# Vision transformer block with cosine-query attention and top-two routed experts

A Trainium2 kernel in raw Bass, and a series of changes to it. Each change is traced through the code, then its result is given.

Patch embedding, attention and routing run over five tiles of 117 tokens, and a step loop of three steps per chunk then runs the experts over 128-row chunks. Expert weights arrive as 64 pieces through seven stage slots: SyncE loads a slot, ScalarE casts it into `hi_w` and raises `hi_done`, and GpSimd, or VectorE for pieces 60 to 63, subtracts to fill `lo_w` and raises `split_pool` or `split_vec`. SyncE reloads a slot only after the rest of the piece seven earlier, and TensorE waits for all eight pieces of an expert before using it. GpSimd interleaves these rests with scattering rows and with adding finished chunks into the output. Every engine runs its own stream in the printed order, and only counted semaphores order one engine against another.

## The inputs

The reference program's inputs, by name, type and shape:

~~~text
x: float32 [64, 4, 96, 96]
L0_tok_ln1_g: float32 [4096]
L0_tok_ln1_b: float32 [4096]
L0_tok_W_proj: float32 [4096, 192]
L0_tok_b_proj: float32 [192]
L0_tok_ln2_g: float32 [192]
L0_tok_ln2_b: float32 [192]
L0_attn_theta: float32 [96]
L0_attn_W_combine: float32 [192, 96]
L0_ffn_router_w: float32 [8, 192]
L0_ffn_Wg: float32 [8, 768, 192]
L0_ffn_Wu: float32 [8, 768, 192]
L0_ffn_Wd: float32 [8, 192, 768]
~~~

## The kernel

This version passes the check below. Parts that the changes do not touch are left out, as marked.

~~~python
import math
from contextlib import ExitStack
import concourse.bass as bass
from concourse import mybir
def vit_tower(nc, x, ln1_g, ln1_b, w_proj, b_proj, ln2_g, ln2_b, theta, w_comb, router,
              w_exp, out, slot_x):
    f32 = mybir.dt.float32
    f16 = mybir.dt.float16
    bf16 = mybir.dt.bfloat16
    i32 = mybir.dt.int32
    u32 = mybir.dt.uint32
    ALU = mybir.AluOpType
    ACT = mybir.ActivationFunctionType
    AX = mybir.AxisListType.X
    TILES, P, KT, TOKX = x.shape
    TOK = TOKX - 1
    ONE_Q = TOK // 32 * 32
    D = w_proj.shape[1]
    D2 = D - P
    KD = KT * P
    SEQ = 9
    IMGS = TOK // SEQ
    SPARE = 128
    NTOK = out.shape[0] - SPARE
    LAST = NTOK - (TILES - 1) * TOK
    Q = theta.shape[0]
    HEADS = 12
    DK = Q // HEADS
    HB = 4
    HA = HEADS // HB
    DX = DK + 1
    E, _, EW = w_exp.shape
    HID = 768
    W2 = 2 * HID
    BLK = 256
    STEPS = HID // BLK
    HT = BLK // P
    CHUNK = P
    MORE = (2 * NTOK - 1) // CHUNK
    CHUNKS = E + MORE
    ROW = D + (P - D2) + 2
    NP = 8
    PW = EW // NP
    STAGES = 7
    GROUPS = [(0, 3), (3, 5)]
    GN = 3
    VEC_TILES = (1, 2, 4)
    EPS = 1e-5
    BIG = 512.0
    MAGIC = 1.5 * 2.0 ** 23
    TURN = 2 * math.pi
    ROOT_SEED = float(0x5F1FFFF9)
    ROOT = ((0.703952253, 0.703952253 * 2.38924456), (0.50000016, 1.50000048))
    EARLY = 4
    YB = 4
    PB = 4
    VEC_PIECES = (60, 61, 62, 63)
    def on_pool(n):
        return n not in VEC_PIECES
    def splits_of(n, pool):
        return sum(on_pool(i) == pool for i in range(n + 1))
    def splits(n):
        return splits_of(n, on_pool(n))
    def spread(ap, dim, n):
        shape = list(ap.shape)
        shape[dim] = n
        return ap.broadcast_to(shape)
    ctx = ExitStack()
    with ctx:
        def sb(name, shape, dt=f32):
            return ctx.enter_context(nc.sbuf_tensor(name, shape, dt))
        def sem(name):
            return ctx.enter_context(nc.semaphore(name))
# ... lines 74 to 82 left out
        GS = 4
        NG = KT // GS
# ... lines 85 to 88 left out
        def carve(size, dt=f32):
            nonlocal at
            at += size
            assert at <= E * EW
            return flat[:, at - size:at].bitcast(dt)
# ... lines 94 to 144 left out
        QP = TILES * HEADS * 32
        QT = GN * HA * TOK
        XN = 2 * GN * TOK
        LATER = 4 * ROW + 3 * CHUNK + 6 * BLK + YB * D
        SHARED = max(QP + QT + XN, LATER)
# ... lines 150 to 153 left out
        PRB = HB * HA * TOK
# ... lines 155 to 175 left out
        HALF = E // 2
# ... lines 177 to 190 left out
        def reuse_shared(words, dt=f32):
            nonlocal at2
            at2 += words
            assert at2 <= SHARED
            return shared[:, at2 - words:at2].bitcast(dt)
# ... lines 196 to 205 left out
        PARTS = 2 * D
# ... lines 207 to 210 left out
        def picks(c):
            return picks3[:, c % PB] if c % PB < 3 else picks1
        BANK = 512
        ps = ctx.enter_context(nc.psum_tensor("ps", [P, 8 * BANK], f32))
        def pcol(b, off, n, rows=P):
            return ps[0:rows, b * BANK + off:b * BANK + off + n]
        Y_BANKS = (3, 6)
        GROUP_AT = (0, 2 * BANK)
        SPARE_AT = (BANK + 256, 2 * BANK + 456)
        XN_AT = ((3 * BANK, 4 * BANK), (5 * BANK, 5 * BANK + 2 * TOK))
        TURN_BANK = (7, 0, 1, 2, 2)
        HOME = (0, 1, 7, 2, 7)
        def group_of(t):
            return 0 if t < GROUPS[0][1] else 1
        def logit_at(t):
            return (3 if t < GROUPS[0][1] else 5) * BANK + BANK - TILES * E + t * E
        def emb_at(t):
            g = group_of(t)
            return GROUP_AT[g] + (t - GROUPS[g][0]) * 256
        def ssq_at(t):
            return (7 if t < GROUPS[0][1] else 2) * BANK + 500 + t
        def in_group(g, off, n, rows):
            return ps[0:rows, GROUP_AT[g] + off:GROUP_AT[g] + off + n]
        def in_bank(g, off, width, n):
            return ps[0:TOK, GROUP_AT[g]:GROUP_AT[g] + n * 256].rearrange("p (t c) -> p t c", c=256)[:, :, off:off + width]
        def scratch(g, n, off=0):
            return ps[0:TOK, SPARE_AT[g] + off:SPARE_AT[g] + off + n]
# ... lines 238 to 313 left out
        N_CONSTS = 7 * 16
        KC = KT // 4
        NSTEP = CHUNKS * STEPS
        def vec_ssq(t):
            return t in VEC_TILES
        def tiles_before(t):
            return sum(vec_ssq(i) == vec_ssq(t) for i in range(t))
        def wait_added(eng, t, j):
            if t < 0 or j < 1:
                return
            eng.wait_ge(sq_used_vec if vec_ssq(t) else sq_used_pool, (NG - 1) * tiles_before(t) + j)
        def wait_x(eng, t, j):
            if t == 0:
                eng.wait_ge(x0_in[j], 16)
            else:
                eng.wait_ge(x_in[t % 2], 16 * ((t + 1) // 2))
        def wait_split(eng, n):
            for pool in (True, False):
                if count := splits_of(n, pool):
                    eng.wait_ge(split_pool if pool else split_vec, count)
        def wait_rows(eng, c):
            d = c - E
            eng.wait_ge(xc_in[d % 4], 16 * (d // 4 + 1))
        def take_rest(eng, ops, n):
            e, j = divmod(n, NP)
            to = 2 * e * EW + j * PW
            eng.wait_ge(hi_done, n + 1)
            ops.tensor_tensor(lo_w[:, to + EW:to + EW + PW], stage[:, n % STAGES, :], hi_w[:, to:to + PW],
                              ALU.subtract).then_inc(split_pool if on_pool(n) else split_vec, 1)
        block = ctx.enter_context(nc.Block())
        @block.sync
        def _(sp):
            def load_pieces(n0, n1):
                for n in range(n0, n1):
                    e, j = divmod(n, NP)
                    k = n % STAGES
                    if n >= STAGES:
                        sp.wait_ge(split_pool if on_pool(n - STAGES) else split_vec, splits(n - STAGES))
                    sp.dma_start(stage[:, k, :], w_exp[e, :, j * PW:(j + 1) * PW]).then_inc(stage_in[k], 16)
            sp.dma_start(gcol[:, :], ln1_g).then_inc(gain_in, 16)
            wsrc = w_proj.rearrange("(p k) d -> p k d", p=P)
            for j in range(4):
                ks = slice(j * KC, (j + 1) * KC)
                sp.dma_start(wraw[:, ks, :], wsrc[:, ks, :]).then_inc(w_in[j], 16)
                sp.dma_start(xbuf[:, 0, ks, :], x[0, :, ks, :]).then_inc(x0_in[j], 16)
            sp.dma_start(bcol[:, :], ln1_b).then_inc(bias_in, 16)
            sp.dma_start(xbuf[:, 1], x[1]).then_inc(x_in[1], 16)
            for dst, src in ((theta_b, theta), (ln2g_b, ln2_g), (ln2b_b, ln2_b), (bproj_b, b_proj)):
                sp.dma_start(dst[:, :], spread(src.rearrange("(o n) -> o n", o=1), 0, P)).then_inc(consts_in, 16)
            sp.dma_start(wcomb[:, :], w_comb).then_inc(consts_in, 16)
            sp.dma_start(rt1[:, :], router[0:P, :]).then_inc(consts_in, 16)
            sp.dma_start(rt2[:, :], router[P:D, :]).then_inc(consts_in, 16)
            load_pieces(0, STAGES)
            sp.wait_ge(pool_consts, 1)
            slots = slot_x.rearrange("(c p) w -> p c w", p=CHUNK)[:, E:CHUNKS, :]
            sp.dma_start(slots[:, :, 0:ROW], spread(blank[:, :].rearrange("p (o w) -> p o w", o=1), 1, MORE)).then_inc(blank_out, 16)
            sp.dma_start(out[NTOK:NTOK + SPARE, :], blank[0:SPARE, 0:D]).then_inc(blank_out, 16)
            load_pieces(STAGES, 2 * STAGES)
            sp.wait_ge(blank_out, 32)
            sp.dma_start(slots[:, :, ROW - 2:ROW - 1].bitcast(i32), spare_row[:, :].rearrange("p (c o) -> p c o", o=1),
                         allow_slow_non_contiguous=True).then_inc(blank_out, 16)
            load_pieces(2 * STAGES, 46)
            sp.wait_ge(h1_kept, len(GROUPS))
            for a, n, rows in ((0, TILES - 1, TOK), (TILES - 1, 1, LAST)):
                sp.dma_start(out[a * TOK:a * TOK + n * rows, :].rearrange("(t p) d -> p t d", p=rows),
                             h1[0:rows, a:a + n, :]).then_inc(out_base, 16)
            load_pieces(46, NP * E)
            sp.wait_ge(scattered, 16 * 2 * TILES)
            for c in range(E, CHUNKS):
                d = c - E
                if d >= 4:
                    sp.wait_ge(y_out[(c - 4) % YB], 16 * ((c - 4) // YB + 1))
                sp.dma_start(xc[:, d % 4, :], slot_x[c * CHUNK:(c + 1) * CHUNK, :]).then_inc(xc_in[d % 4], 16)
            for j in range(YB):
                sp.wait_ge(y_out[j], 16 * (CHUNKS // YB))
        @block.gpsimd
        def _(pool):
            steps = [0]
            def link(ins):
                steps[0] += 1
                ins.then_inc(pchain, 1)
                pool.wait_ge(pchain, steps[0])
# ... lines 396 to 405 left out
            g.memset(blank[:, :], 0.0)
            g.memset(ones_b[:, :], 1.0)
            g.memset(qp[:, :, :, :], 1.0)
            g.memset(cum[:, :, :], 0.0)
# ... lines 410 to 420 left out
            def square_adds(t):
# ... lines 422 to 426 left out
                g.tensor_tensor(acc[:, 0:2], acc[:, 0:2], acc[:, 2:4], ALU.add).then_inc(ssq_ready_pool, 1)
            def rests(n0, n1):
                for n in range(n0, n1):
                    if on_pool(n):
                        take_rest(pool, g, n)
            def low_parts(gr):
                t0, t1 = GROUPS[gr]
                pool.wait_ge(parts_high, gr + 1)
                g.tensor_tensor(parts[0:TOK, t0:t1, D:P + P], xs[0:TOK, t0:t1, 0, P:D], parts[0:TOK, t0:t1, P:D], ALU.subtract)
                g.tensor_tensor(parts[0:TOK, t0:t1, P + P:], xs[0:TOK, t0:t1, 0, 0:P], parts[0:TOK, t0:t1, 0:P],
                                ALU.subtract).then_inc(parts_ready, 1)
            square_adds(0)
            rests(0, 10)
            square_adds(3)
            for t in range(TILES):
                for k in range(2):
                    g.iota(xs[:, t, k, ROW - 2:ROW - 1].bitcast(i32), pattern=[[0, 1]], base=t * TOK, channel_multiplier=1)
            rests(10, 36)
            low_parts(0)
            rests(36, 38)
            low_parts(1)
            rests(38, 40)
            pool.wait_ge(hot_ready, len(GROUPS))
            g.tensor_tensor(gap[0:TOK, :], top[0:TOK, :, 1], top[0:TOK, :, 0], ALU.subtract).then_inc(gap_ready, 1)
            pool.wait_ge(place_ready, 1)
            g.tensor_tensor(meta[0:TOK, :, :, 0], spread(row_no[0:TOK, :].rearrange("p (t o) -> p t o", o=1), 2, E),
                            place[0:TOK, 0:TILES, :], ALU.subtract)
            pool.wait_ge(share_ready, 1)
            link(g.tensor_tensor(wsel[0:TOK, 1, :], wsel[0:TOK, 0, :], gexp[0:TOK, :], ALU.mult))
            for k in range(2):
                last = g.tensor_tensor(wboth[0:TOK, k], hot[0:TOK, k], spread(wsel[0:TOK, k, :].rearrange("p (t o) -> p t o", o=1), 2, E), ALU.mult)
            link(last)
            link(g.tensor_tensor(wboth[0:TOK, 2], wboth[0:TOK, 0], wboth[0:TOK, 1], ALU.add))
            link(g.tensor_copy(meta[0:TOK, :, :, 1], wboth[0:TOK, 2]))
            link(g.tensor_tensor(wboth[0:TOK, 0], wboth[0:TOK, 2], meta[0:TOK, :, :, 1], ALU.subtract))
            g.tensor_scalar(meta[0:TOK, :, :, 2], wboth[0:TOK, 0], 4096.0, None, ALU.mult).then_inc(meta_ready, 1)
            def over(w):
                return spread(w.rearrange("p (o e) -> p o e", o=1), 1, TILES)
            link(g.tensor_scalar(full[:, :], place[:, TILES, :], 1.0 / CHUNK, -1.0 / CHUNK - 0.5 + 0.5 / CHUNK, ALU.mult, ALU.add))
            link(g.tensor_scalar(full[:, :], full[:, :], MAGIC, None, ALU.add))
            more, ends = cum[:, 0, HALF:], cum[:, 1, HALF:]
            link(g.tensor_scalar(base[:, :], full[:, :], MAGIC, 0.0, ALU.subtract, ALU.max))
            link(g.tensor_copy(more, base[:, :]))
            link(g.tensor_tensor(ends, more, cum[:, 0, HALF - 1:HALF - 1 + E], ALU.add))
            link(g.tensor_tensor(more, ends, cum[:, 1, HALF - 2:HALF - 2 + E], ALU.add))
            link(g.tensor_tensor(ends, more, cum[:, 0, HALF - 4:HALF - 4 + E], ALU.add))
            g.tensor_tensor(cmp[:, :, :], c_iota[:, :, :], spread(cum[:, 1:2, HALF:], 1, MORE), ALU.subtract)
            link(g.tensor_tensor(base[:, :], ends, base[:, :], ALU.subtract))
            g.tensor_scalar(cmp[:, :, :], cmp[:, :, :], 0.0, None, ALU.is_ge)
# ... lines 476 to 481 left out
            link(g.tensor_tensor(posm[0:TOK, 0], posm[0:TOK, 0], over(base[0:TOK, :]), ALU.mult))
            g.tensor_scalar(cexp[:, :], cexp[:, :], float(E - 1), None, ALU.min)
            link(g.tensor_tensor(posm[0:TOK, 1], place[0:TOK, 0:TILES, :], over(home[0:TOK, :]), ALU.add))
            g.tensor_tensor(cexp[:, :], cexp[:, :], pow8[:, :], ALU.mult)
# ... lines 486 to 500 left out
            def scatter_rows(n0, n1):
                for n in range(n0, n1):
                    t, k = divmod(n, 2)
                    rows = TOK if t < TILES - 1 else LAST
                    pool.indirect_dma_start(
                        out=slot_x, out_offset=bass.IndirectOffsetOnAxis(ap=posi[0:rows, k, t:t + 1], axis=0),
                        in_=xs[0:rows, t, k, :], in_offset=None).then_inc(scattered, 16)
            def add_out(c):
                pool.wait_ge(y_ready, c + 1)
                if c < E:
                    rows = slot_row[:, c:c + 1]
                else:
                    wait_rows(pool, c)
                    rows = xc[:, (c - E) % 4, ROW - 2:ROW - 1].bitcast(u32)
                if c:
                    pool.wait_ge(y_out[(c - 1) % YB], 16 * ((c - 1) // YB + 1))
                pool.indirect_dma_start(
                    out=out, out_offset=bass.IndirectOffsetOnAxis(ap=rows, axis=0),
                    in_=yc[:, c % YB, :], in_offset=None, compute_op=ALU.add).then_inc(y_out[c % YB], 16)
            pool.wait_ge(blank_out, 48)
            pool.wait_ge(xs_ready, len(GROUPS))
            pool.wait_ge(out_base, 32)
            rests(40, 48)
            add_out(0)
            rests(48, 50)
            scatter_rows(0, 2)
            add_out(1)
            rests(50, 52)
            scatter_rows(2, 4)
            add_out(2)
            rests(52, 54)
            scatter_rows(4, 7)
            add_out(3)
            rests(54, 56)
            scatter_rows(7, 10)
            rests(56, 60)
            add_out(4)
            for c in range(5, CHUNKS):
                add_out(c)
        @block.scalar
        def _(sc):
            a = nc.scalar
            def squares(t, j0, j1):
                for j in range(j0, j1):
                    wait_x(sc, t, j * GS // KC)
                    if j == 0 and t >= 2:
                        sc.wait_ge(ssq_done, t - 1)
                    if j > 2:
                        wait_added(sc, t, j - 2)
                    elif j > 0:
                        wait_added(sc, t - 1, j + NG - 3)
                    dst = ssq[:, t % 2] if j == 0 else sq[:, ((NG - 1) * t + j) % 2]
                    a.activation(dst, xbuf[:, t % 2, j * GS:(j + 1) * GS, 0:TOK], ACT.Square).then_inc(sq_ready, 1)
            def high_parts(n0, n1):
                for n in range(n0, n1):
                    e, j = divmod(n, NP)
                    to = 2 * e * EW + j * PW
                    if n == NP * 2:
                        sc.wait_ge(csum_ready, 1)
                    if n == NP * EARLY:
                        sc.wait_ge(tok_done, TILES)
                        sc.wait_ge(ssq_done, TILES)
                        sc.wait_ge(blank_out, 48)
                        sc.wait_ge(vec_consts, 1)
                    sc.wait_ge(stage_in[n % STAGES], 16 * (n // STAGES + 1))
                    a.copy(hi_w[:, to:to + PW], stage[:, n % STAGES, :]).then_inc(hi_done, 1)
            def load_x(t):
                sc.wait_ge(tok_done, t - 1)
                sc.wait_ge(sq_ready, NG * (t - 1))
                sc.dma_start(xbuf[:, t % 2], x[t]).then_inc(x_in[t % 2], 16)
            def cosine(n, dst, left, turned):
                sc.wait_ge(left_ready, n + 1)
                a.activation(turned, left, ACT.Abs).then_inc(abs_ready, 1)
                sc.wait_ge(abs_ready, n + 1)
                a.activation(dst, turned, ACT.Sin, bias=halfpi[0:TOK, 0:1], scale=-TURN).then_inc(cos_ready, 1)
            def cosine_of(gr):
                t0, t1 = GROUPS[gr]
                near = in_bank(gr, 0, Q, t1 - t0)
                cosine(gr + 1, near, in_bank(gr, Q, Q, t1 - t0), near)
            def turned(t):
                sc.wait_ge(qT_done, t + 1)
                if t >= GN:
                    sc.wait_ge(scores_done, t - GN + 1)
                a.copy(qT[:, t % GN], pcol(TURN_BANK[t], 0, HA * TOK).rearrange("p (a t) -> p a t", a=HA)).then_inc(qT_ready, 1)
# ... lines 585 to 591 left out
            def weighed_out(t):
                sc.wait_ge(pv_done, t + 1)
                if t >= 2:
                    sc.wait_ge(back_done, t - 1)
                a.copy(pvT[:, t % 2], pcol(HOME[t], 0, HA * TOK).rearrange("p (a t) -> p a t", a=HA)).then_inc(pvT_ready, 1)
            def outputs(t):
                sc.wait_ge(oT_done, t + 1)
                if t >= GN:
                    sc.wait_ge(proj_done, 1)
                a.copy(oT[:, t % GN, :], pcol(HOME[t], 0, TOK, Q)).then_inc(oT_ready, 1)
            def keep_h1(g):
                t0, t1 = GROUPS[g]
                sc.wait_ge(xn_ready, g + 1)
                a.copy(h1[0:TOK, t0:t1, :], in_bank(g, 0, D, t1 - t0)).then_inc(h1_kept, 1)
            def rows(g):
                t0, t1 = GROUPS[g]
                n = t1 - t0
                sc.wait_ge(xn_ready, g + 1)
                sc.wait_ge(xnT_done, g + 1)
                if g:
                    sc.wait_ge(logits_done, g)
                for k, (at, rows_k) in enumerate(zip(XN_AT[g], (P, D2))):
                    last = a.copy(xnT[0:rows_k, k, 0:n, :], ps[0:rows_k, at:at + n * TOK].rearrange("p (t c) -> p t c", t=n))
                last.then_inc(xnT_ready, 1)
                a.copy(parts[0:TOK, t0:t1, 0:D], xs[0:TOK, t0:t1, 0, 0:D]).then_inc(parts_high, 1)
            def both_choices(g):
                t0, t1 = GROUPS[g]
                for k in range(2):
                    if k:
                        a.copy(xs[0:TOK, t0:t1, k, 0:D], xs[0:TOK, t0:t1, 0, 0:D])
                    last = a.copy(xs[0:TOK, t0:t1, k, D:ROW - 2], xs[0:TOK, t0:t1, 0, P:D])
                last.then_inc(xs_ready, 1)
# ... lines 624 to 626 left out
            squares(1, 0, NG)
            high_parts(0, 5)
            sc.wait_ge(tok_done, 2)
            a.copy(c1_row, ps[ONE_Q:TOKX, emb_at(0):emb_at(0) + D]).then_inc(c1_ready, 1)
            load_x(3)
            for j in range(NG):
                squares(2, j, j + 1)
                if 2 <= j < 7:
                    high_parts(3 + j, 4 + j)
            theta_angle = [ps[0:TOK, 4 * BANK + i * Q:4 * BANK + (i + 1) * Q] for i in range(2)]
            cosine(0, ctheta[0:TOK, :], theta_angle[1], theta_angle[0])
            high_parts(10, 12)
            squares(3, 0, 3)
            load_x(4)
            for j in range(3, NG):
                squares(3, j, j + 1)
                if j < 6:
                    high_parts(9 + j, 10 + j)
            high_parts(15, 16)
            squares(4, 0, 3)
            high_parts(16, 17)
            cosine_of(0)
            squares(4, 3, NG)
            high_parts(17, 24)
            turned(0)
            turned(1)
            turned(2)
            attend(0)
            high_parts(24, 25)
            weighed_out(0)
            attend(1)
            high_parts(25, 26)
            weighed_out(1)
            attend(2)
            high_parts(26, 27)
            weighed_out(2)
            high_parts(27, 28)
            cosine_of(1)
            turned(3)
            outputs(0)
            outputs(1)
            turned(4)
            outputs(2)
            attend(3)
            high_parts(28, 29)
            weighed_out(3)
            attend(4)
            high_parts(29, 30)
            weighed_out(4)
            high_parts(30, 31)
            outputs(3)
            outputs(4)
            rows(0)
            keep_h1(0)
            both_choices(0)
            high_parts(31, 37)
            rows(1)
            keep_h1(1)
            both_choices(1)
            high_parts(37, 40)
            sc.wait_ge(gap_ready, 1)
            a.activation(gexp[0:TOK, :], gap[0:TOK, :], ACT.Exp).then_inc(gexp_ready, 1)
            high_parts(40, 42)
            def silu(n):
                sc.wait_ge(gu_done, n + 1)
                if n >= 2:
                    sc.wait_ge(hid_ready, n - 1)
                a.activation(act[:, n % 2, :], pcol(n % 3, 0, BLK), ACT.Silu).then_inc(act_ready, 1)
            def hidden_high(n):
                sc.wait_ge(hidT_done, n + 1)
                a.copy(hh[:, n % 2], pcol(4 + n % 2, 0, BLK).rearrange("p (h t) -> p h t", h=HT)).then_inc(hh_ready, 1)
            def rows_high(c):
                sc.wait_ge(xcT_done, c + 1)
                a.copy(x1h[:, c % 2], pcol(7, 0, 2 * CHUNK).rearrange("p (k t) -> p k t", k=2)).then_inc(xh_ready, 1)
                if c < E:
                    a.copy(x1l[:, c % 2, :], pcol(7, 2 * CHUNK, CHUNK)).then_inc(xcT_ready, 1)
            def finish(c):
                sc.wait_ge(down_done, c + 1)
                if c < E:
                    sc.wait_ge(meta_read, c + 1)
                    w = slot_w[:, 0, c:c + 1]
                else:
                    wait_rows(sc, c)
                    w = xc[:, (c - E) % 4, ROW - 1:ROW]
                if c >= YB:
                    sc.wait_ge(y_out[c % YB], 16 * (c // YB))
                a.activation(yc[:, c % YB, :], pcol(Y_BANKS[c % 2], 0, D), ACT.Copy, scale=w).then_inc(y_ready, 1)
            rows_high(0)
            high = 42
            for n in range(NSTEP):
                c, r = divmod(n, STEPS)
                silu(n)
                if n >= 1:
                    hidden_high(n - 1)
                if r == 1 and c + 1 < CHUNKS:
                    rows_high(c + 1)
                if r == 2 and c:
                    finish(c - 1)
                more = min(2 if r == 0 and c else 1, NP * E - high)
                high_parts(high, high + more)
                high += more
            hidden_high(NSTEP - 1)
            finish(CHUNKS - 1)
        @block.vector
        def _(dve):
            v = nc.vector
            steps = [0]
            def link(ins):
                steps[0] += 1
                ins.then_inc(vchain, 1)
                dve.wait_ge(vchain, steps[0])
            def rests(n0, n1):
                for n in range(n0, n1):
                    take_rest(dve, v, n)
            def mark(ins):
                steps[0] += 1
                ins.then_inc(vchain, 1)
            def root(g, step, unit=1.0):
                t0, t1 = GROUPS[g]
                n = t1 - t0
                vv, w = scratch(g, n), scratch(g, n, n)
                y = rs[0:TOK, t0:t1]
# ... lines 749 to 751 left out
                elif step == 1:
                    mark(v.tensor_scalar(rsi[0:TOK, t0:t1], vv.bitcast(i32), -0.5, ROOT_SEED, ALU.mult, ALU.add))
                else:
                    newton, part_n = divmod(step - 2, 3)
                    at = y if newton else rsi[0:TOK, t0:t1].bitcast(f32)
                    c, d = (k * unit if newton else k for k in ROOT[newton])
                    if part_n == 0:
                        mark(v.tensor_tensor(w, at, vv, ALU.mult))
                    elif part_n == 1:
                        mark(v.scalar_tensor_tensor(w, w, -c, at, ALU.mult, ALU.mult))
                    else:
                        mark(v.scalar_tensor_tensor(y, w, d, at, ALU.add, ALU.mult))
            def stats(g, src):
# ... lines 765 to 771 left out
            def gains(j):
                dve.wait_ge(w_in[j], 16)
                ks = slice(j * KC, (j + 1) * KC)
                v.tensor_tensor(gw[:, ks, 0:D], wraw[:, ks, :], spread(gcol[:, ks].rearrange("p (k o) -> p k o", o=1), 2, D),
                                ALU.mult).then_inc(gw_ready, 1)
            v.memset(gw[:, :, D:D + 1], -1.0 / KD)
            v.memset(either[:, :, :], 0.0)
            dve.wait_ge(pool_iota, 1)
            v.tensor_scalar(ident[:, :], diff[:, :], 0.0, None, ALU.is_equal)
            v.tensor_scalar(before[:, :], diff[:, :], 0.0, None, ALU.is_lt)
            img = imgd[:, :, :].rearrange("p i r -> p (i r)")
            v.tensor_scalar(mask_f[:, 0, :], img, 0.0, None, ALU.is_equal)
# ... lines 784 to 822 left out
            for j in range(1, NG):
                square_add(1, j)
                bias_step(16 + 2 * j)
                bias_step(17 + 2 * j)
            dve.wait_ge(csum_step, KT)
            v.tensor_tensor(csum, csum, pcol(6, 0, D), ALU.add).then_inc(csum_ready, 1)
            dve.wait_ge(consts_in, N_CONSTS)
# ... lines 830 to 848 left out
                def less_mean(t):
                    return v.scalar_tensor_tensor(own(t), c1[0:TOK, :], small[0:TOK, 0, t:t + 1], own(t), ALU.mult, ALU.add)
                def centred(t):
                    return v.scalar_tensor_tensor(own(t), own(t), mv[0:TOK, t, 0:1], ln2g_b[0:TOK, :], ALU.subtract, ALU.mult)
# ... lines 853 to 896 left out
            def weighed(t):
# ... lines 898 to 902 left out
                v.tensor_tensor(o[0:TOK, t % GN, :].rearrange("p (h d) -> p h d", d=DK), pv[:, :, 0:DK],
                                spread(rden[0:TOK, :].rearrange("p (h o) -> p h o", o=1), 2, DK), ALU.mult).then_inc(o_ready, 1)
                dve.wait_ge(o_ready, t + 1)
            def normed(g):
# ... lines 907 to 950 left out
            def pick(c, val_c):
                if c >= PB:
                    dve.wait_ge(xcT_done, c - PB + 3)
                v.tensor_tensor(picks(c)[0:TOK], spread(slot1[0:TOK, :].rearrange("p (o c) -> p o c", o=1), 1, TILES),
                                spread(val_c, 2, CHUNK), ALU.is_equal).then_inc(picks_ready, 1)
            dve.wait_ge(ranks_done, 1)
            te = TILES * E
            ranks = pcol(6, 0, te).rearrange("p (t e) -> p t e", e=E)
            chosen = ps[0:TOK, 6 * BANK + te + E:6 * BANK + 2 * te + E].rearrange("p (t e) -> p t e", e=E)
            dve.wait_ge(either_ready, len(GROUPS))
            link(v.scalar_tensor_tensor(chosen, ranks[0:TOK], 1.0, either[0:TOK, 0:TILES, :], ALU.add, ALU.mult))
# ... lines 962 to 966 left out
            def gate(n):
                dve.wait_ge(act_ready, n + 1)
                if n >= 2:
                    dve.wait_ge(hidT_done, n - 1)
                v.tensor_tensor(hid[:, n % 2, :], act[:, n % 2, :], pcol(n % 3, BLK, BLK), ALU.mult).then_inc(hid_ready, 1)
            def hidden_low(n):
                dve.wait_ge(hh_ready, n + 1)
                v.tensor_tensor(hl[:, n % 2], pcol(4 + n % 2, 0, BLK).rearrange("p (h t) -> p h t", h=HT), hh[:, n % 2],
                                ALU.subtract).then_inc(hidT_ready, 1)
            def rows_low(c):
                dve.wait_ge(xh_ready, c + 1)
                v.tensor_tensor(x1l[:, c % 2, :], pcol(7, 0, CHUNK), x1h[:, c % 2, 0, :], ALU.subtract)
                v.tensor_tensor(x1h[D2:P, c % 2, 1, :], ps[D2:P, 7 * BANK + CHUNK:7 * BANK + 2 * CHUNK], x1h[D2:P, c % 2, 1, :],
                                ALU.subtract).then_inc(xcT_ready, 1)
            def slot_facts(c):
# ... lines 982 to 987 left out
            def shares():
                dve.wait_ge(gexp_ready, 1)
                link(v.tensor_scalar(wsel[0:TOK, 2, :], gexp[0:TOK, :], 1.0, None, ALU.add))
                v.reciprocal(wsel[0:TOK, 0, :], wsel[0:TOK, 2, :]).then_inc(share_ready, 1)
            for n in range(NSTEP):
                c, r = divmod(n, STEPS)
                gate(n)
                if n >= 1:
                    hidden_low(n - 1)
                if n == 0:
                    shares()
                if r == 1 and E <= c + 1 < CHUNKS:
                    rows_low(c + 1)
                if r == 1 and c + 2 < E:
                    pick(c + 2, slot_val[0:TOK, :, c + 2:c + 3])
                if r == 2 and 1 <= c <= E:
                    slot_facts(c - 1)
                if c in (5, 6) and r != 1:
                    rests(60 + 2 * (c - 5) + r // 2, 61 + 2 * (c - 5) + r // 2)
            hidden_low(NSTEP - 1)
        @block.tensor
        def _(pe):
            mm = nc.tensor.matmul
            tr = nc.tensor.transpose
            def embed(t, k0, k1):
                m = TOKX if t == 0 else TOK
                dst = ps[0:m, emb_at(t):emb_at(t) + D + 1]
                for k in range(k0, k1):
                    if k % KC == 0 and (t == 0 or k == 0):
                        wait_x(pe, t, k // KC)
                        if t == 0:
                            pe.wait_ge(gw_ready, k // KC + 1)
                    last = mm(dst, xbuf[:, t % 2, k, 0:m], gw[:, k, :], start=k == 0, stop=k == KT - 1)
                if k1 == KT:
                    last.then_inc(tok_done, 1)
            def square_sum(t):
                if vec_ssq(t):
                    wait_added(pe, t, NG - 1)
                else:
                    pe.wait_ge(ssq_ready_pool, tiles_before(t) + 1)
                terms = GS if vec_ssq(t) else 2
                for i in range(terms):
                    last = mm(ps[0:TOK, ssq_at(t):ssq_at(t) + 1], ssq[:, t % 2, i, :], mean_k[:, 0:1], start=i == 0, stop=i == terms - 1)
                last.then_inc(ssq_done, 1)
            def turn_queries(t):
                pe.wait_ge(q_ready, group_of(t) + 1)
                if t == 4:
                    pe.wait_ge(qT_ready, t)
                for i in range(HA):
                    src = qp[0:TOK, t, i * HB:(i + 1) * HB].rearrange("p h d -> p (h d)")
                    last = tr(pcol(TURN_BANK[t], i * TOK, TOK), src, ident[0:TOK, 0:TOK])
                last.then_inc(qT_done, 1)
            def scores(t):
                pe.wait_ge(qT_ready, t + 1)
                if t:
                    pe.wait_ge(probs_ready, t)
                for b in range(HB):
                    r = slice(32 * b, 32 * b + 32)
                    dst = ps[0:TOK, (3 + b) * BANK:(3 + b) * BANK + HA * TOK]
                    mm(dst, mask[r, 0, :], spread(mask[r, 1:2, :], 1, HA), start=True, stop=False)
                for i in range(HA):
                    for b in range(HB):
                        q8 = qT[32 * b:32 * b + DK, t % GN, i, :]
                        last = mm(ps[0:TOK, (3 + b) * BANK + i * TOK:(3 + b) * BANK + (i + 1) * TOK], q8, q8, start=False, stop=i == HA - 1)
                last.then_inc(scores_done, 1)
            def weigh(t):
                pe.wait_ge(probs_ready, t + 1)
                if t in (0, 1):
                    pe.wait_ge(qT_ready, t + 2)
                if t == 3:
                    pe.wait_ge(qT_ready, TILES)
                if t == 4:
                    pe.wait_ge(oT_ready, 3)
                for i in range(HA):
                    for b in range(HB):
                        c = HOME[t] * BANK + i * TOK
                        last = mm(ps[32 * b:32 * b + 32, c:c + TOK], qp[0:TOK, t, i * HB + b, :], probs[0:TOK, t % 2, b, i, :],
                                  start=True, stop=True)
                last.then_inc(pv_done, 1)
            def turn_back(t):
                pe.wait_ge(pvT_ready, t + 1)
                for i in range(HA):
                    last = tr(pcol(HOME[t], i * P, P, TOK), pvT[:, t % 2, i, :], ident[:, :])
                last.then_inc(back_done, 1)
            def turn_outputs(t):
                pe.wait_ge(o_ready, t + 1)
                tr(pcol(HOME[t], 0, TOK, Q), o[0:TOK, t % GN, :], ident[0:TOK, 0:TOK]).then_inc(oT_done, 1)
            def project(g):
                t0, t1 = GROUPS[g]
                pe.wait_ge(oT_ready, t1)
                for t in range(t0, t1):
                    last = mm(in_group(g, (t - t0) * 256, D, TOK), oT[:, t % GN, :], wcomb[:, :], start=True, stop=True)
                last.then_inc(proj_done, 1)
            def turn_normed(g):
# ... lines 1082 to 1087 left out
            def route(g):
                t0, t1 = GROUPS[g]
                pe.wait_ge(xnT_ready, g + 1)
                for i in range(t1 - t0):
                    mm(ps[0:TOK, logit_at(t0 + i):logit_at(t0 + i) + E], xnT[:, 0, i, :], rt1[:, :], start=True, stop=False)
                    last = mm(ps[0:TOK, logit_at(t0 + i):logit_at(t0 + i) + E], xnT[0:D2, 1, i, :], rt2[:, :], start=False, stop=True)
                last.then_inc(logits_done, 1)
            embed(0, 0, KT)
            embed(1, 0, KC)
            square_sum(0)
            embed(1, KC, KT)
            embed(2, 0, KT // 2)
            square_sum(1)
            embed(2, KT // 2, KT - KC)
            pe.wait_ge(csum_ready, 1)
            mm(pcol(6, D, D), ones[:, :], csum, start=True, stop=True)
            pe.wait_ge(vec_consts, 1)
            pe.wait_ge(c1_ready, 1)
            mm(pcol(6, 0, D, TOK), pick_one, c1_row, start=True, stop=True).then_inc(c_bcast, 1)
            embed(2, KT - KC, KT)
            square_sum(2)
            embed(3, 0, KT)
            embed(4, 0, KT - KC)
            pe.wait_ge(consts_in, N_CONSTS)
            turn_queries(0)
            turn_queries(1)
            turn_queries(2)
            embed(4, KT - KC, KT)
            square_sum(3)
            square_sum(4)
            scores(0)
            scores(1)
            weigh(0)
            turn_back(0)
            scores(2)
            weigh(1)
            turn_back(1)
            weigh(2)
            turn_back(2)
            turn_queries(3)
            turn_outputs(0)
            turn_outputs(1)
            turn_queries(4)
            turn_outputs(2)
            scores(3)
            project(0)
            scores(4)
            weigh(3)
            turn_back(3)
            weigh(4)
            turn_back(4)
            turn_outputs(3)
            turn_outputs(4)
            project(1)
            turn_normed(0)
            route(0)
            turn_normed(1)
            route(1)
            pe.wait_ge(either_ready, len(GROUPS))
            mm(pcol(6, 0, (TILES + 1) * E), before[:, :], either[:, :, :].rearrange("p t e -> p (t e)"), start=True, stop=False)
            for t in range(TILES):
                last = mm(pcol(6, (t + 1) * E, (TILES - t) * E), ones_b[:, :], spread(either[:, t:t + 1, :], 1, TILES - t),
                          start=False, stop=t == TILES - 1)
            last.then_inc(ranks_done, 1)
            def seat(c):
                for t in range(TILES):
                    rows = TOK if t < TILES - 1 else LAST
                    mm(pcol(7, 3 * CHUNK, 3), picks(c)[0:rows, t, :], meta[0:rows, t, c, :], start=t == 0, stop=t == TILES - 1)
            def turn_rows(c):
                if c:
# ... lines 1158 to 1163 left out
                if c < E:
                    pe.wait_ge(picks_ready, c + 1)
                    pe.wait_ge(parts_ready, len(GROUPS))
                    for part_n in range(3):
                        for t in range(TILES):
                            rows = TOK if t < TILES - 1 else LAST
                            last = mm(pcol(7, part_n * CHUNK, CHUNK), parts[0:rows, t, part_n * P:(part_n + 1) * P], picks(c)[0:rows, t, :],
                                      start=t == 0, stop=t == TILES - 1)
                    last.then_inc(xcT_done, 1)
                else:
                    wait_rows(pe, c)
                    d = c - E
# ... lines 1176 to 1180 left out
            TOP = 8 ** MORE - 1
            def offset(c):
                return c * 2 * EW if c < E else pe.snap(offs[c % 2], min_val=0, max_val=(E - 1) * 2 * EW)
            def part_w(which, off, col, n):
                w = hi_w if which == 0 else lo_w
                if isinstance(off, int):
                    at = off + which * EW + col
                    return w[:, at:at + n]
                return w[:, bass.ds(off + (which * EW + col), n)]
            def gate_up(n, off):
# ... lines 1191 to 1198 left out
                mm(dst, x1h[:, c % 2, 1, :], part_w(0, off, k2, 2 * BLK), start=False, stop=False)
                mm(dst, x1h[:, c % 2, 1, :], part_w(1, off, k2, 2 * BLK), start=False, stop=True).then_inc(gu_done, 1)
            def turn_hidden(n):
                pe.wait_ge(hid_ready, n + 1)
# ... lines 1203 to 1222 left out
            for n in range(NSTEP):
                c, r = divmod(n, STEPS)
                if r == 0:
                    if c < E:
                        wait_split(pe, NP * (c + 1) - 1)
                    if c == E:
                        pe.wait_ge(word_ready, 1)
# ... lines 1230 to 1244 left out
def kernel(x, L0_tok_ln1_g, L0_tok_ln1_b, L0_tok_W_proj, L0_tok_b_proj, L0_tok_ln2_g, L0_tok_ln2_b,
# ... lines 1246 to 1249 left out
    P, PATCH, SEQ, IMGS, TILES, BLK = 128, 32, 9, 13, 5, 256
    x = np.asarray(x)
    B, C, H, W = x.shape
    tok = x.reshape(B, C, H // PATCH, PATCH, W // PATCH, PATCH).transpose(0, 2, 4, 3, 5, 1).reshape(B * SEQ, -1)
    K = tok.shape[1]
    KT = K // P
    TOK = IMGS * SEQ
# ... lines 1257 to 1261 left out
    E, HID, D = Wg.shape
# ... lines 1263 to 1276 left out
    args = [nc.dram_tensor(k, a.shape, mybir.dt.from_np(a.dtype), kind="ExternalInput").ap() for k, a in ins.items()]
    n_tok = B * SEQ
    chunks = E + (2 * n_tok - 1) // P
    args.append(nc.dram_tensor("out", (n_tok + 128, D), mybir.dt.float32, kind="ExternalOutput").ap())
    args.append(nc.dram_tensor("slot_x", (chunks * P, 2 * P + 2), mybir.dt.float32, kind="Internal").ap())
# ... lines 1282 to 1285 left out
~~~

## The check

Each version is built for the chip and then run in the instruction-level simulator with its race detector on. The run must end, and the outputs must be finite and agree with the reference within bounds. A version can fail by a data race (a PSUM bank conflict among them), a semaphore race, a deadlock, NaN or inf, wrong values, a read of memory that it has not written, or a refusal by the build. The simulator fills memory that was never written with NaN and refuses most reads of bytes that still belong to an earlier tile.

## Change 1, to the kernel above

~~~diff
--- before.py
+++ after.py
@@ -686,7 +686,6 @@
             high_parts(37, 40)
             sc.wait_ge(gap_ready, 1)
             a.activation(gexp[0:TOK, :], gap[0:TOK, :], ACT.Exp).then_inc(gexp_ready, 1)
-            high_parts(40, 42)
             def silu(n):
                 sc.wait_ge(gu_done, n + 1)
                 if n >= 2:
@@ -712,7 +711,7 @@
                     sc.wait_ge(y_out[c % YB], 16 * (c // YB))
                 a.activation(yc[:, c % YB, :], pcol(Y_BANKS[c % 2], 0, D), ACT.Copy, scale=w).then_inc(y_ready, 1)
             rows_high(0)
-            high = 42
+            high = 40
             for n in range(NSTEP):
                 c, r = divmod(n, STEPS)
                 silu(n)
@@ -1107,14 +1106,13 @@
             embed(2, KT - KC, KT)
             square_sum(2)
             embed(3, 0, KT)
-            embed(4, 0, KT - KC)
+            embed(4, 0, KT)
+            square_sum(3)
+            square_sum(4)
             pe.wait_ge(consts_in, N_CONSTS)
             turn_queries(0)
             turn_queries(1)
             turn_queries(2)
-            embed(4, KT - KC, KT)
-            square_sum(3)
-            square_sum(4)
             scores(0)
             scores(1)
             weigh(0)
~~~

The change drops high_parts(40, 42) before the step loop, which now starts at high = 40, and moves the end of embed(4) with square_sum(3) and square_sum(4) ahead of turn_queries(0). Two things are to be checked: whether the loop raises hi_done in time for every rests and wait_split, and whether the squares that square_sum(4) awaits are produced without any result of turn_queries.

`high_parts(37, 40)` ends at piece 39. The loop then casts three pieces in chunk 0 and four in each later chunk, so `high` is 43, 47, 51, 55, 59 and 63 after chunks 0 to 5. `rests(40, 48)` needs `hi_done` 48, which step 6 gives; until then ScalarE uses slots freed by rests 33 to 40, and `finish` waits on `y_out` only from chunk 4. Ahead of `finish(0)` to `finish(4)` the casts need rests up to 38, 42, 46, 50 and 54, and GpSimd issues rests up to 47, 49, 51, 53 and 59 before the matching `add_out`. `rests(56, 60)` needs 60, given in step 15, and stands before `add_out(4)`, so piece 63 gets its slot in step 18. VectorE asks for 61 to 64 in steps 15, 17, 18 and 20; the casts come in steps 15 to 18. TensorE wants piece 63 only at step 21.

`square_sum(4)` waits on `sq_used_vec`, the adds over ScalarE's squares of tile 4. ScalarE issues `squares(4, 0, 3)` and `squares(4, 3, NG)` before `turned(0)`, which holds its wait on `qT_done`; `cosine_of(0)` between them works on group 0, whose embedding ended with `embed(2, KT - KC, KT)`. The turned queries go to banks 7, 0 and 1, while `embed(4, 0, KT)` and both sums keep their order in bank 2.

Verdict: it passes the check.

Result: the version passed the check.

## Change 2, on top of change 1

~~~diff
--- before.py
+++ after.py
@@ -679,13 +679,14 @@
             rows(0)
             keep_h1(0)
             both_choices(0)
-            high_parts(31, 37)
+            high_parts(36, 42)
             rows(1)
             keep_h1(1)
             both_choices(1)
-            high_parts(37, 40)
+            high_parts(42, 45)
             sc.wait_ge(gap_ready, 1)
             a.activation(gexp[0:TOK, :], gap[0:TOK, :], ACT.Exp).then_inc(gexp_ready, 1)
+            high_parts(45, 48)
             def silu(n):
                 sc.wait_ge(gu_done, n + 1)
                 if n >= 2:
@@ -711,7 +712,7 @@
                     sc.wait_ge(y_out[c % YB], 16 * (c // YB))
                 a.activation(yc[:, c % YB, :], pcol(Y_BANKS[c % 2], 0, D), ACT.Copy, scale=w).then_inc(y_ready, 1)
             rows_high(0)
-            high = 40
+            high = 48
             for n in range(NSTEP):
                 c, r = divmod(n, STEPS)
                 silu(n)
~~~

The change sets two late high_parts calls on ScalarE to (36, 42) and (42, 45), adds high_parts(45, 48) after gexp, and starts the step loop at high = 48. Two things are to be checked: whether every piece is cast exactly once, so that hi_done at n + 1 means piece n is in hi_w, and whether stage_in for pieces 45 to 47 can arrive before silu(0) runs.

ScalarE now goes from `high_parts(30, 31)` to `high_parts(36, 42)`, so pieces 31 to 35 are never cast and `hi_done` stands at 31. Piece 36 still arrives, because its load waits only for rest 29, and its cast raises `hi_done` to 32. GpSimd, inside `rests(10, 36)`, waits for 32 before rest 31 and takes that count. `take_rest` then reads `hi_w` for expert 3, piece 7, columns that no copy wrote. A guard for early users of `experts` stands at `n == NP * EARLY`, which is 32; skipping 32 drops that guard too, though `outputs(4)` already implies its `tok_done` and `ssq_done`.

Piece 47 needs slot 5, whose load waits for rest 40. GpSimd reaches rest 40 only after `share_ready`, which VectorE raises after `gate(0)`, which waits for `silu(0)`, which stands behind `high_parts(45, 48)`. That circle is a second fault, a deadlock. Rest 31 precedes rest 40 in GpSimd's stream, so the unwritten columns are read first.

Verdict: it reads memory that it has not written, or goes out of bounds.

Result: the version read memory that it had not written, or went out of bounds.

~~~text
RuntimeError: Attempt to read data for sbuf tensor experts (id: 6) accessed memory that's partially uninitialized
~~~

## Change 3, on top of change 1

~~~diff
--- before.py
+++ after.py
@@ -686,6 +686,7 @@
             high_parts(37, 40)
             sc.wait_ge(gap_ready, 1)
             a.activation(gexp[0:TOK, :], gap[0:TOK, :], ACT.Exp).then_inc(gexp_ready, 1)
+            high_parts(40, 42)
             def silu(n):
                 sc.wait_ge(gu_done, n + 1)
                 if n >= 2:
@@ -711,7 +712,7 @@
                     sc.wait_ge(y_out[c % YB], 16 * (c // YB))
                 a.activation(yc[:, c % YB, :], pcol(Y_BANKS[c % 2], 0, D), ACT.Copy, scale=w).then_inc(y_ready, 1)
             rows_high(0)
-            high = 40
+            high = 42
             for n in range(NSTEP):
                 c, r = divmod(n, STEPS)
                 silu(n)
~~~

The change puts high_parts(40, 42) back between the gexp activation and the step loop on ScalarE, and starts that loop at high = 42. Two things are to be checked: whether the high_parts calls still cover each piece once and in order, so that hi_done counts pieces, and whether stage_in for pieces 40 and 41 can arrive without any work that follows on ScalarE.

The calls before the loop end at `high_parts(37, 40)`; the added call takes 40 and 41, and the loop starts at 42. Three casts in chunk 0 and four in each later chunk bring `high` to 45, 49, 53, 57 and 61, and `min` ends it at 64 in step 16. Each piece is cast once, in rising order, on ScalarE's strict FIFO queue, so `hi_done` n + 1 stands for pieces 0 to n.

Pieces 40 and 41 use slots 5 and 6 and need 96 on their `stage_in`. SyncE loads both inside `load_pieces(2 * STAGES, 46)`, after `split_pool` 34 and 35. Those counts are rests 33 and 34 in `rests(10, 36)`, fed by `high_parts(31, 37)`, which is earlier on ScalarE.

Ahead of `finish(0)` to `finish(4)` the loop casts up to pieces 47, 51, 55, 59 and 63, whose slots need rests 40, 44, 48, 52 and 56. GpSimd has issued rests up to 47, 49, 51, 53 and 59 before the matching `add_out`, so no `y_ready` wait withholds a slot.

Verdict: it passes the check.

Result: the version passed the check.

## Change 4, on top of change 3

~~~diff
--- before.py
+++ after.py
@@ -1009,6 +1009,10 @@
         def _(pe):
             mm = nc.tensor.matmul
             tr = nc.tensor.transpose
+            def keep_busy(bank, n):
+                for _ in range(n):
+                    mm(pcol(bank, 0, BANK), before[:, :], spread(ones_b[:, :].rearrange("p (o c) -> p o c", o=1), 1, BANK // P),
+                       start=True, stop=True)
             def embed(t, k0, k1):
                 m = TOKX if t == 0 else TOK
                 dst = ps[0:m, emb_at(t):emb_at(t) + D + 1]
@@ -1114,15 +1118,21 @@
             turn_queries(0)
             turn_queries(1)
             turn_queries(2)
+            keep_busy(3, 5)
             scores(0)
+            keep_busy(7, 8)
             scores(1)
             weigh(0)
+            keep_busy(7, 3)
             turn_back(0)
             scores(2)
             weigh(1)
+            keep_busy(7, 3)
             turn_back(1)
             weigh(2)
+            keep_busy(3, 3)
             turn_back(2)
+            keep_busy(3, 6)
             turn_queries(3)
             turn_outputs(0)
             turn_outputs(1)
~~~

The change defines keep_busy, which issues full-bank matmuls of before and ones_b whose results go unused, and calls it on banks 3 and 7 among the attention steps on TensorE. Two things are to be checked: whether before and ones_b are fully written and ordered ahead of TensorE's first such read, and whether every live value in banks 3 and 7 has been read before each keep_busy overwrites it.

VectorE writes `before` with one `tensor_scalar`, ahead in its stream of the add that raises `csum_ready`, and TensorE has waited for `csum_ready`. GpSimd's `g.memset(ones_b[:, :], 1.0)` precedes the add that raises `ssq_ready_pool`, which `square_sum(0)` awaits; each Q7 core runs its instructions in order. Both operands stay live for the ranks matmuls. The moving operand is 4 × 128 = 512 columns, exactly one bank.

`keep_busy(3, 5)` runs before `scores(0)`, the first of bank 3's uses as scores, `XN_AT`, `logit_at` and `Y_BANKS`. Bank 7 holds the turned queries of tile 0, which ScalarE has copied out when `scores(0)` passes `qT_ready` 1. It also holds group 0's sums of squares; `turn_queries(1)` and `turn_queries(2)` already overwrite that group's embeddings and root scratch after `q_ready`, so its statistics are finished.

`weigh(2)` next fills bank 7, and from there the calls use bank 3. `weigh(2)` has waited for `probs_ready` 3, the very count that lets `scores(3)` overwrite bank 3. The following `scores` and `weigh` matmuls begin with `start=True`, so leftover sums do not enter.

Verdict: it passes the check.

Result: the version passed the check.

## Change 5, on top of change 1

~~~diff
--- before.py
+++ after.py
@@ -686,6 +686,7 @@
             high_parts(37, 40)
             sc.wait_ge(gap_ready, 1)
             a.activation(gexp[0:TOK, :], gap[0:TOK, :], ACT.Exp).then_inc(gexp_ready, 1)
+            high_parts(40, 42)
             def silu(n):
                 sc.wait_ge(gu_done, n + 1)
                 if n >= 2:
@@ -721,9 +722,9 @@
                     rows_high(c + 1)
                 if r == 2 and c:
                     finish(c - 1)
-                more = min(2 if r == 0 and c else 1, NP * E - high)
-                high_parts(high, high + more)
-                high += more
+                if high < NP * E:
+                    high_parts(high, high + 1)
+                    high += 1
             hidden_high(NSTEP - 1)
             finish(CHUNKS - 1)
         @block.vector
~~~

The change adds high_parts(40, 42) after the gexp activation on ScalarE and makes the step loop cast one piece per step while high is below NP * E. Two things are to be checked: whether each piece is cast once, so that hi_done at n + 1 means piece n is in hi_w, and whether the loop raises hi_done in time for VectorE's rests and TensorE's wait_split.

The loop still begins at `high = 40`, a line of the version it starts from. The added call casts pieces 40 and 41, and steps 0 and 1 cast them again. `hi_done` 41 comes from the first cast of piece 40, ahead of `silu(0)`. GpSimd reaches `rests(40, 48)` after `share_ready`, which VectorE raises after `gate(0)`, hence after `silu(0)`. The second copy into piece 40 of `hi_w` is ScalarE's next instruction behind `silu(0)`, and no semaphore orders GpSimd's read of those columns against it. The count is also two ahead: rest 42 needs 43, which that repeated copy supplies, so a chip could read piece 42 before it is cast.

After step n `hi_done` is 43 + n, so 59 after step 16. VectorE's `rests(60, 61)` calculation in step 15 needs 61. In step 17 ScalarE's `hidden_high(16)` waits for `turn_hidden(16)`, which waits for `hid_ready` 17 from `gate(16)`, behind that rest. This second fault is a deadlock in chunk 5; GpSimd meets rest 40 long before.

Verdict: it fails with a data race.

Result: the version failed with a data race.

~~~text
RaceCondition: Single-core race (core 0)
READ(experts) without proper synchronization with prior op WRITE(experts) which is Activation instruction #131, but this READ is only synchronized with Activation instructions through #130.
Prior Instruction I-942 : ACT TensorCopy wait:S[stage_in5]>=96 out=[dt.float16@experts_set+42240:[[67584, 128], [1, 528]]] in=[dt.float32@stage_set+2640:[[3696, 128], [1, 528]]]  update:S[hi_done]++1
Current Instruction I-476 :  PL TensorTensor wait:S[hi_done]>=41 out=[dt.bfloat16@experts_set+46464:[[67584, 128], [1, 528]]] in=[dt.float32@stage_set+2640:[[3696, 128], [1, 528]], dt.float16@experts_set+42240:[[67584, 128], [1, 528]]] op=AluOpType.subtract  update:S[split_pool]++1
~~~
